# A change to a kernel

A Trainium2 kernel in raw Bass. Each change is traced through the code before it is run; then its result is given, and at the end why.

## The inputs

The reference program's inputs, by name, type and shape:

~~~text
L0_attn_x: float32 [8, 256, 256]
L0_attn_Wq: float32 [256, 256]
L0_attn_bq: float32 [256]
L0_attn_Wk: float32 [64, 256]
L0_attn_bk: float32 [64]
L0_attn_Wv: float32 [64, 256]
L0_attn_bv: float32 [64]
L0_attn_Wo: float32 [256, 256]
L0_attn_bo: float32 [256]
L0_attn_q_gain: float32 [16]
L0_ffn_router_w: float32 [8, 256]
L0_ffn_gate_w: float32 [8, 512, 256]
L0_ffn_up_w: float32 [8, 512, 256]
L0_ffn_down_w: float32 [8, 256, 512]
~~~

## The kernel

This version passes the check below. Parts that the changes do not touch are left out, as marked.

~~~python
from contextlib import ExitStack
import numpy as np
import concourse.bass as bass
from concourse import mybir
F32, F16, BF16 = (mybir.dt.float32, mybir.dt.float16, mybir.dt.bfloat16)
I32 = mybir.dt.int32
ALU, ACT, AX = (mybir.AluOpType, mybir.ActivationFunctionType, mybir.AxisListType)
P = 128
B, S, D = (8, 256, 256)
H, KVH = (16, 4)
HD = D // H
E, I = (8, 512)
# ... lines 13 to 16 left out
BT = 4
BLK = BT * P
KD = D // P
KI = I // P
QKVW = D + 2 * KVH * HD
QK = H + KVH
G = H // KVH
# ... lines 24 to 31 left out
RANGES = {'pre': (3, 3), 'fp': (4, 31), 'wp': (3, 7), 'ff': (4, 35), 'ap': (8, 23), 'qk': (9, 24), 'a3': (10, 25), 'hd': (12, 27), 'pw': (13, 28), 'os': (14, 29), 'op': (15, 30), 'st': (24, 35)}
CUTS = sorted({n for a, b in RANGES.values() for n in (a, b + 1) if n >= 4} | {5, 7})
RUNS = list(zip(CUTS, CUTS[1:]))
def active(n):
    return {f for f, (a, b) in RANGES.items() if a <= n <= b}
class Lane:
    def __init__(self, sem, stage, labels, extra=0):
        self.sem, self.labels = (sem, labels)
# ... lines 40 to 44 left out
    def at(self, n, label):
        return (self.sem, self.value(n, label))
def build(nc, d):
    with ExitStack() as ctx:
        def sb(name, shape, dt):
            return ctx.enter_context(nc.sbuf_tensor(name, shape, dt))
        def sem(name):
            return ctx.enter_context(nc.semaphore(name))
        X = sb('X', [P, NT, D], F32)
        W = sb('W', [P, E, 2, 3, W3], F16)
        room = sb('room', [P, 3 * W3], F32)
# ... lines 56 to 62 stand in the diff
        def part(*shape):
            nonlocal used
            size = int(np.prod(shape))
# ... lines 66 to 73 left out
        HS = sb('HS', [P, 2, 2, KI, BLK], F16)
# ... lines 75 to 85 left out
        RW = sb('RW', [P, KD, E], F32)
        WQKV = sb('WQKV', [P, KD, QKVW], F32)
        WO = sb('WO', [P, KD, D], F32)
# ... lines 89 to 95 left out
        NSIN = sb('NSIN', [P, 2, HD // 2], F32)
        ident = sb('ident', [P, P], F32)
        ident16 = sb('ident16', [P, P], F16)
# ... lines 99 to 105 stand in the diff
        EC = sb('EC', [P, 1], F32)
        PR = sb('PR', [P, E], F32)
        EQ = sb('EQ', [P, E, E], F32)
# ... lines 109 to 121 stand in the diff
        VS = sb('VS', [P, 3, 2, KVH, VW], BF16)
        QT = sb('QT', [P, 2, 2, H // 2, P], F16)
        KT = sb('KT', [P, 2, KVH, 2, 2, P], F16)
        MX = sb('MX', [P, 2, G], F32)
        NB = sb('NB', [P, 2, G], F32)
# ... lines 127 to 129 left out
        OS = sb('OS', [P, D], F32)
        OT = sb('OT', [P, KD, P], F32)
        GB = [ctx.enter_context(nc.psum_tensor(f'G{i}', [P, BLK], F32)) for i in range(2)]
        UB = [ctx.enter_context(nc.psum_tensor(f'U{i}', [P, BLK], F32)) for i in range(2)]
        YB = ctx.enter_context(nc.psum_tensor('YB', [P, BLK], F32))
        BA, BB, BC = (ctx.enter_context(nc.psum_tensor(f'B{c}', [P, BLK], F32)) for c in 'ABC')
# ... lines 136 to 138 left out
        s_w = [sem(f's_w{j}') for j in range(3)]
        s_early = [sem(f's_early{j}') for j in range(3)]
        s_i1, s_i2 = (sem('s_i1'), sem('s_i2'))
# ... lines 142 to 156 stand in the diff
        def steps(eng, body):
            for a, b in RUNS:
                if b - a == 1:
                    body(a, active(a))
# ... lines 161 to 169 left out
        def had(n, act):
            return active(n - 1) if isinstance(n, int) else act
        def pe_gu(eng, n, act, i):
# ... lines 173 to 185 left out
            for j, bank in ((0, GB[i % 2]), (1, UB[i % 2])):
# ... lines 187 to 189 left out
                for k in range(KD):
                    for wl, xl in ((0, 0), (0, 1), (1, 0)):
                        if new and wl == 1 and (k == 0):
                            eng.wait_ge(*L['v_wp'].at(n if h else n - 1, f'lo.{j}.{1 - h}'))
                        mm = eng.matmul(bank[:, :], W[:, e, wl, j, k * I + m * P:k * I + (m + 1) * P], XS16[:, xpar(n), xl, k, :, :].rearrange('p a b -> p (a b)'), start=q == 0, stop=q == 3 * KD - 1)
                        q += 1
            mm.then_inc(L['p_gu'].sem, 1)
        def y_bank(act, i):
            return YB if i % 2 == 0 or act & {'hd', 'pw'} else BC
        def pe_y(eng, n, act, i, bank=None, ks=range(KI)):
# ... lines 200 to 202 left out
            bank = bank or y_bank(act, i)
# ... lines 204 to 213 left out
            for k in ks:
                for hl, wl in ((0, 0), (0, 1), (1, 0)):
                    if m == 0 and wl == 0:
                        eng.wait_ge(*L['g_ff' if hl else 'a_ff'].at(n if h else n - 1, f"{('lo' if hl else 'hi')}{KI * par + k}"))
                    mm = eng.matmul(bank[:, 0:D], HS[:, par, hl, k, m * P:(m + 1) * P], W[:, e, wl, 2, k * D:(k + 1) * D], start=k + hl + wl == 0, stop=k == KI - 1 and hl == 1)
            if ks[-1] == KI - 1:
                mm.then_inc(L['p_y'].sem, 1)
        def pe_tp(eng, lane, ready, n, k_, bank, c):
            eng.wait_ge(*L[ready].at(n, 'xn'))
            for k in range(KD):
                mm = eng.transpose(bank[:, c + k * P:c + (k + 1) * P], LN[k_][4][:, k * P:(k + 1) * P], ident[:, :])
            mm.then_inc(L[lane].sem, 1)
        def pe_lg(eng, n, bank):
            eng.wait_ge(*L['a_xt'].at(n, 'xt'))
            for k in range(KD):
# ... lines 229 to 246 stand in the diff
            eng.wait_ge(*L['v_a3'].at(n, 'klo1'))
            eng.wait_ge(*L['a_a3'].at(n, 'khi1'))
            qs = QS[:, :, :, :].rearrange('p h s c -> p (h s c)')
            ks = KS[:, :, :, :, :].rearrange('p h u s c -> p (h u s c)')
            a16, b16 = (BA[:, :].bitcast(F16), BB[:, :].bitcast(F16))
            for j in range(H // 2):
                mm = eng.transpose(a16[:, j * P:(j + 1) * P], qs[:, j * P:(j + 1) * P], ident16[:, :])
            mm.then_inc(L['p_a3'].sem, 1)
            for j in range(KVH):
                mm = eng.transpose(b16[:, j * P:(j + 1) * P], ks[:, j * P:(j + 1) * P], ident16[:, :])
            mm.then_inc(L['p_a3'].sem, 1)
        def pe_scores(eng, n, act, it):
            par, kv = ((n - 12) // 2 % 2, 2 * (n % 2) + it)
            if it == 0:
                eng.wait_ge(*L['a_a3'].at(n - 1 if 'a3' in act else 25, 'qe'))
                eng.wait_ge(*L['v_a3'].at(n - 1 if 'a3' in act else 25, 'ke1'))
            if it == 0:
# ... lines 264 to 274 stand in the diff
            mm.then_inc(L['p_hd'].sem, 1)
            if it == 0:
# ... lines 277 to 318 stand in the diff
                    o = BC[:, (qt * G + g) * VW:(qt * G + g + 1) * VW]
# ... lines 320 to 333 stand in the diff
                mm = eng.transpose(BB[:, k * P:(k + 1) * P], OS[:, k * P:(k + 1) * P], ident[:, :])
            mm.then_inc(L['p_op'].sem, 1)
# ... lines 336 to 342 stand in the diff
            for k in range(KD):
                mm = eng.matmul(BB[:, D:2 * D], OT[:, k, :], WO[:, k, :], start=k == 0, stop=k == KD - 1)
            mm.then_inc(L['p_op'].sem, 1)
        def pe_body(eng, n, act):
            for p in range(16):
# ... lines 348 to 350 left out
                elif not (isinstance(n, int) and n == 4 and (i < 4)):
                    pe_y(eng, n, act, i)
                if p == 0 and isinstance(n, int) and (n == RANGES['qk'][0]):
                    eng.wait_ge(s_aw, 16 * 11)
                if p == 0 and 'qk' in act:
# ... lines 356 to 363 stand in the diff
                    if 'hd' in act:
                        eng.wait_ge(*L['a_hd'].at(n, 'e0.3'))
# ... lines 366 to 385 stand in the diff
                    if 'hd' in act:
                        eng.wait_ge(*L['a_hd'].at(n, 'e1.3'))
                    elif 'a3' in act:
                        eng.wait_ge(*L['a_a3'].at(n, 'qe'))
                    elif 'ap' in act:
                        eng.wait_ge(*L['a_ap'].at(n, 'xt'))
# ... lines 392 to 399 stand in the diff
            eng.wait_ge(*L['v_ff'].at(n - 1 if i < 2 else n, f'h{(i - 2) % 8}'))
            apart(eng, n - 1 if i < 2 else n)
            eng.activation(TS[:, i % 2, :], GB[i % 2][:, :], ACT.Tanh, scale=TSC[:, e, :]).then_inc(L['a_ff'].sem, 1)
# ... lines 403 to 407 left out
            eng.activation(HS[:, h, 0, m, :], H32[:, i % 2, :], ACT.Copy).then_inc(L['a_ff'].sem, 1)
# ... lines 409 to 418 left out
            eng.activation(EX[:, :], bank[:, 0:E], ACT.Exp, bias=NM[:, 0:1], accum_out=ES[:, 0:1]).then_inc(L['a_rt'].sem, 1)
        def act_wp(eng, n, x, js):
# ... lines 421 to 424 left out
            for j in js:
                eng.activation(W[:, e, 0, j, :], raw[:, j, :], ACT.Copy, scale=SCW[:, j:j + 1]).then_inc(L['a_wp'].sem, 1)
                if j == 2:
                    eng.activation(raw[:, j, :], raw[:, j, :], ACT.Copy, scale=SCW[:, j:j + 1]).then_inc(L['a_wp'].sem, 1)
# ... lines 429 to 435 stand in the diff
                    s, p = (BA[:, g * P:(g + 1) * P], P32[:, 0, g, :])
                else:
                    s = (BB, BC)[g // 2][:, g % 2 * 2 * P:(g % 2 + 1) * 2 * P].rearrange('p (a b) -> p a b', a=2)
# ... lines 439 to 448 stand in the diff
                eng.wait_ge(*L['p_qk'].at(n, 'qkv'))
            eng.activation(LN['a'][5][:, :, :].rearrange('p a b -> p (a b)'), BA[:, D:2 * D], ACT.Copy).then_inc(L['a_ap'].sem, 1)
        def act_a3_hi(eng, n):
            eng.wait_ge(*L['v_a3'].at(n, 'r'))
            eng.wait_ge(*L['p_a3'].at(n - 1, 'kt'))
            q = RA[:, 0:H * HD].rearrange('p (h c) -> p h c', c=HD)
            k = RA[:, H * HD:].rearrange('p (h c) -> p h c', c=HD)
            eng.activation(QS[:, :, 0:4:2, :], q.unsqueeze(2).broadcast_to([P, H, 2, HD]), ACT.Copy).then_inc(L['a_a3'].sem, 1)
            for s in range(2):
                eng.activation(KS[:, :, :, s, :], k.unsqueeze(2).broadcast_to([P, KVH, 2, HD]), ACT.Copy).then_inc(L['a_a3'].sem, 1)
# ... lines 459 to 461 left out
            eng.activation(QT[:, (n - 10) // 2 % 2, n % 2, :, :].rearrange('p a b -> p (a b)'), BA[:, :].bitcast(F16), ACT.Copy).then_inc(L['a_a3'].sem, 1)
# ... lines 463 to 465 left out
            eng.activation(OT[:, :, :].rearrange('p a b -> p (a b)'), BB[:, 0:D], ACT.Copy).then_inc(L['a_op'].sem, 1)
# ... lines 467 to 473 left out
                    eng.activation(EX4[:, :, :], LG4[:, :, :], ACT.Exp).then_inc(L['a_pre'].sem, 1)
# ... lines 475 to 504 left out
            eng.scalar_tensor_tensor(TS[:, i % 2, :], TS[:, i % 2, :], 1.0, GB[i % 2][:, :], ALU.add, ALU.mult).then_inc(L['v_ff'].sem, 1)
# ... lines 506 to 510 left out
            eng.scalar_tensor_tensor(H32[:, i % 2, :], TS[:, i % 2, :], H_C, UB[i % 2][:, :], ALU.mult, ALU.mult).then_inc(L['v_ff'].sem, 1)
# ... lines 512 to 519 left out
            eng.tensor_tensor(WTC[:, h, :], WT[:, blk(n), :, e], CF[:, e, :].broadcast_to([P, BT]), ALU.mult).then_inc(L['v_wc'].sem, 1)
        def dve_y(eng, n, act, i, bank=None):
# ... lines 522 to 527 left out
            eng.scalar_tensor_tensor(x, (bank or y_bank(act, i))[:, 0:D], WTC[:, 1 - h, m:m + 1], x, ALU.mult, ALU.add).then_inc(L['v_y'].sem, 1)
        def dve_ln(eng, n, lane, k, t):
            ST, MV, VE, _, _, _ = LN[k]
# ... lines 531 to 536 left out
        def dve_xn(eng, n, lane, glane, k, t, free):
            _, MV, _, RS, XN, _ = LN[k]
# ... lines 539 to 541 left out
        def dve_split(eng, n):
            XT = LN['f'][5]
# ... lines 544 to 547 left out
            eng.tensor_scalar(XS16[:, par, 0, :, c, :], XT[:, :, :], XS, None, ALU.mult).then_inc(L['v_sp'].sem, 1)
            eng.wait_ge(*L['v_sp'].at(n, 'xh'))
            eng.scalar_tensor_tensor(XS16[:, par, 1, :, c, :], XT[:, :, :], XS, XS16[:, par, 0, :, c, :], ALU.mult, ALU.subtract).then_inc(L['v_sp'].sem, 1)
        def dve_rt1(eng, n, bank):
            eng.wait_ge(*L['p_lg'].at(n, 'lg'))
            eng.tensor_reduce(NM[:, :], bank[:, 0:E], AX.X, ALU.max, negate=True).then_inc(L['v_rt'].sem, 1)
        def dve_rt2(eng, n):
            eng.wait_ge(*L['a_rt'].at(n, 'ex'))
            eng.reciprocal(EC[:, :], ES[:, :]).then_inc(L['v_rt'].sem, 1)
            eng.wait_ge(*L['v_rt'].at(n, 'rc'))
            eng.tensor_scalar(PR[:, :], EX[:, :], EC[:, 0:1], None, ALU.mult).then_inc(L['v_rt'].sem, 1)
# ... lines 559 to 561 left out
            eng.tensor_tensor(EQ[:, :, :], pf, pe, ALU.is_equal).then_inc(L['v_rt'].sem, 1)
            eng.tensor_tensor(GT[:, :, :], pf, pe, ALU.is_gt).then_inc(L['v_rt'].sem, 1)
        def dve_rt3(eng, n):
            eng.wait_ge(*L['g_rt'].at(n, 'bp'))
            eng.tensor_reduce(CUM[:, :], EQ[:, :, :], AX.X, ALU.add).then_inc(L['v_rt'].sem, 1)
            eng.wait_ge(*L['v_rt'].at(n, 'cum'))
            eng.scalar_tensor_tensor(WT[:, n // BT % (NT // BT), n % BT, :], CUM[:, :], TOP_P, PR[:, :], ALU.is_le, ALU.mult).then_inc(L['v_rt'].sem, 1)
# ... lines 569 to 576 left out
                eng.tensor_reduce(MXW[:, j:j + 1], raw[:, j, :], AX.X, ALU.max, apply_absolute_value=True).then_inc(L['v_wp'].sem, 1)
# ... lines 578 to 580 left out
            eng.tensor_scalar(MAW[:, :], MAW[:, :], 1e-30, None, ALU.max).then_inc(L['v_wp'].sem, 1)
            eng.wait_ge(*L['v_wp'].at(n, f'cl{x}'))
            eng.tensor_scalar(PEW[:, :].bitcast(I32), MAW[:, :].bitcast(I32), 2139095040, None, ALU.bitwise_and).then_inc(L['v_wp'].sem, 1)
            eng.wait_ge(*L['v_wp'].at(n, f'pe{x}'))
            eng.reciprocal(SCW[:, :], PEW[:, :]).then_inc(L['v_wp'].sem, 1)
            eng.wait_ge(*L['v_wp'].at(n, f'rc{x}'))
            eng.tensor_scalar(SCW[:, :], SCW[:, :], 2.0 ** WTOP, None, ALU.mult).then_inc(L['v_wp'].sem, 1)
            eng.tensor_scalar(TSC[:, e, :], PEW[:, 0:1], TANH_C, None, ALU.mult).then_inc(L['v_wp'].sem, 1)
            eng.tensor_tensor(GUD[:, :], PEW[:, 0:1], PEW[:, 1:2], ALU.mult).then_inc(L['v_wp'].sem, 1)
            eng.wait_ge(*L['v_wp'].at(n, f'gu{x}'))
            eng.tensor_scalar(CF[:, e, :], GUD[:, :], PEW[:, 2:3], CF_C, ALU.mult, ALU.mult).then_inc(L['v_wp'].sem, 1)
# ... lines 592 to 594 left out
            eng.scalar_tensor_tensor(W[:, e, 1, j, :], loaded(n, x)[:, j, :], SCW[:, j:j + 1], W[:, e, 0, j, :], ALU.mult, ALU.subtract).then_inc(L['v_wp'].sem, 1)
# ... lines 596 to 598 left out
            eng.tensor_tensor(QKV[:, :], BA[:, 0:QKVW], BQKV[:, :], ALU.add).then_inc(L['v_qk'].sem, 1)
        def dve_ss(eng, n):
            eng.wait_ge(*L['g_qk'].at(n, 'sq'))
            eng.tensor_reduce(SS[:, :], SQ[:, :].rearrange('p (h c) -> p h c', c=HD), AX.X, ALU.add).then_inc(L['v_qk'].sem, 1)
            eng.wait_ge(*L['v_qk'].at(n, 'ss'))
            eng.tensor_scalar(MS[:, :], SS[:, :], 1.0 / HD, RMS_EPS, ALU.mult, ALU.add).then_inc(L['v_qk'].sem, 1)
# ... lines 605 to 611 stand in the diff
            eng.tensor_tensor(RB[:, :, a, :], q4[:, :, 1 - a, :], table[:, n % 2, :].unsqueeze(1).broadcast_to([P, QK, HD // 2]), ALU.mult).then_inc(L['v_a3'].sem, 1)
        def dve_r(eng, n):
            eng.wait_ge(*L['v_a3'].at(n, 'rb1'))
            eng.wait_ge(*L['g_a3'].at(n, 'ra'))
            eng.tensor_tensor(RA[:, :], RA[:, :], RB[:, :, :, :].rearrange('p h a c -> p (h a c)'), ALU.add).then_inc(L['v_a3'].sem, 1)
# ... lines 617 to 620 left out
            eng.tensor_tensor(QS[:, :, 1:4:2, :], q.unsqueeze(2).broadcast_to([P, H, 2, HD]), QS[:, :, 0:4:2, :], ALU.subtract).then_inc(L['v_a3'].sem, 1)
            eng.wait_ge(*L['a_a3'].at(n, 'khi1'))
            for s in range(2):
                eng.tensor_tensor(KS[:, :, :, 2 + s, :], k.unsqueeze(2).broadcast_to([P, KVH, 2, HD]), KS[:, :, :, s, :], ALU.subtract).then_inc(L['v_a3'].sem, 1)
        def dve_ke(eng, n, act):
# ... lines 626 to 630 left out
            for h in range(2):
                lo, hi = (h * P // 2, (h + 1) * P // 2)
                eng.tensor_copy(KT[lo:hi, par, :, h, t, :], b16[lo:hi, :, :]).then_inc(L['v_a3'].sem, 1)
        def dve_max(eng, n, it, qt):
            kv = 2 * (n % 2) + it
# ... lines 636 to 638 left out
                eng.tensor_reduce(out, x, AX.X, ALU.max).then_inc(L['v_hd'].sem, 1)
# ... lines 640 to 642 left out
                eng.scalar_tensor_tensor(NB[:, qt, :], MX[:, qt, :], -1.0, AG[:, kv, :], ALU.mult, ALU.mult).then_inc(L['v_hd'].sem, 1)
            if qt == 0:
# ... lines 645 to 648 left out
                bias(0, f'mx{it}.0')
            else:
                top(2)
                bias(1, f'mx{it}.2')
# ... lines 653 to 659 stand in the diff
            eng.reciprocal(RC[:, :], o[:, :, VW - 1]).then_inc(L[lane].sem, 1)
            eng.tensor_reduce(RD[:, :, :], o[:, :, 0:3 * HD].rearrange('p g (s c) -> p g c s', s=3), AX.X, ALU.add).then_inc(L[lane].sem, 1)
        def dve_ob(eng, n, lane, sfx, m, kv):
            eng.wait_ge(*L[lane].at(n, f'rd{sfx}'))
            eng.tensor_tensor(OB[:, (m - 12) // 2 % 2, :, kv, :].rearrange('p t (g c) -> p t g c', c=HD), RD[:, :, :].rearrange('p (t g) c -> p t g c', t=2), RC[:, :].rearrange('p (t g) -> p t g', t=2).unsqueeze(3).broadcast_to([P, 2, G, HD]), ALU.mult).then_inc(L[lane].sem, 1)
# ... lines 665 to 668 left out
            eng.tensor_tensor(x, BB[:, D:2 * D], x, ALU.add).then_inc(L['v_op'].sem, 1)
# ... lines 670 to 702 left out
        def dve_body(eng, n, act):
# ... lines 704 to 706 left out
            for p in range(16):
                i = p // 2
                if p == 0 and 'fp' in act:
                    dve_fp_ready(eng, n, act)
                    dve_ln(eng, n, 'v_ln', 'f', n % NT)
                if p == 0 and 'a3' in act:
                    dve_qn(eng, n)
                if p == 1 and 'qk' in act:
                    dve_qb(eng, n)
# ... lines 716 to 723 stand in the diff
                if p in (3, 11):
                    if 'hd' in act:
# ... lines 726 to 728 left out
                    if 'hd' in act:
                        dve_max(eng, n, p // 8, 1)
                if p == 3 and 'ap' in act:
                    dve_xn(eng, n, 'v_al', 'g_al', 'a', n - 8, 'p_ap')
                if p == 5 and 'a3' in act:
# ... lines 734 to 739 stand in the diff
                    dve_wc(eng, n, act, 0)
                if p == 9 and 'a3' in act:
# ... lines 742 to 749 stand in the diff
                if 'wp' in act and (not (last and p > 7)):
                    if p % 8 == 1:
# ... lines 752 to 768 left out
                if p % 2 == 0:
# ... lines 770 to 775 left out
                    if p in (6, 14) and 'wp' in act and (not (last and p == 14)):
                        dve_wlo(eng, n, p // 8, 1)
                    if p == 2 and 'ap' in act:
                        eng.wait_ge(*L['v_y'].at(n, 'y0'))
# ... lines 780 to 790 stand in the diff
                    dve_wc(eng, n, act, 1)
                if p == 15 and 'fp' in act:
# ... lines 793 to 796 left out
            eng.tensor_tensor(HS[:, h, 1, m, :], H32[:, i % 2, :], HS[:, h, 0, m, :], ALU.subtract).then_inc(L['g_ff'].sem, 1)
        def pool_rs(eng, n, vlane, glane, k):
            _, _, VE, RS, _, _ = LN[k]
# ... lines 800 to 803 left out
            eng.tensor_tensor(EQ[:, :, :], EQ[:, :, :], LOW[:, :, :], ALU.mult).then_inc(L['g_rt'].sem, 1)
            eng.wait_ge(*L['g_rt'].at(n, 'eq'))
            eng.tensor_tensor(EQ[:, :, :], EQ[:, :, :], GT[:, :, :], ALU.add).then_inc(L['g_rt'].sem, 1)
            eng.wait_ge(*L['g_rt'].at(n, 'b'))
            eng.tensor_tensor(EQ[:, :, :], EQ[:, :, :], PR[:, :].unsqueeze(1).broadcast_to([P, E, E]), ALU.mult).then_inc(L['g_rt'].sem, 1)
        def pool_rank4(eng):
            lane = L['g_pre']
            eq = EQ4[:, :, :, :].rearrange('p a b c -> p a (b c)')
# ... lines 812 to 820 left out
            eng.partition_all_reduce(MAW[:, :], MXW[:, :], P, bass.bass_isa.ReduceOp.max).then_inc(L['g_wp'].sem, 1)
        def pool_wlo(eng, n, x):
            e = 2 * (n - 4) + 1 + x
            eng.wait_ge(*L['a_wp'].at(n, f'sc{x}.2'))
            eng.tensor_tensor(W[:, e, 1, 2, :], loaded(n, x)[:, 2, :], W[:, e, 0, 2, :], ALU.subtract).then_inc(L['g_wp'].sem, 1)
        def pool_bo(eng, n):
            eng.wait_ge(*L['v_al'].at(n, 'xn'))
# ... lines 828 to 835 stand in the diff
            eng.tensor_tensor(RR[:, :], MS[:, :], MH[:, :], ALU.pow).then_inc(L['g_qk'].sem, 1)
            eng.wait_ge(*L['g_qk'].at(n, 'rr'))
            eng.tensor_tensor(RR[:, 0:H], RR[:, 0:H], SGN[:, :], ALU.mult).then_inc(L['g_qk'].sem, 1)
        def pool_ra(eng, n):
            eng.wait_ge(*L['v_a3'].at(n, 'qn'))
# ... lines 841 to 843 left out
            eng.tensor_tensor(RA[:, :].rearrange('p (h c) -> p h c', c=c8), QN[:, :].rearrange('p (h c) -> p h c', c=c8), COS[:, n % 2, :].unsqueeze(1).broadcast_to([P, 2 * QK, c8]), ALU.mult).then_inc(L['g_a3'].sem, 1)
# ... lines 845 to 868 left out
        def pool_body(eng, n, act):
            first = isinstance(n, int) and n == 4
            last = isinstance(n, int) and n == 7
            for p in range(16):
                i = p // 2
                if p == 0 and 'fp' in act:
                    pool_rs(eng, n, 'v_ln', 'g_ln', 'f')
                if p == 1 and 'a3' in act:
                    pool_ra(eng, n)
                if 'wp' in act and (not (last and p > 7)):
                    if p % 8 == 3:
# ... lines 880 to 886 stand in the diff
                if first and p == 5:
                    pool_rank4(eng)
                if isinstance(n, int) and p == 0 and (n == RANGES['ap'][0]):
                    eng.wait_ge(s_aw, 16 * 11)
                if isinstance(n, int) and p == 0 and (n == RANGES['qk'][0]):
# ... lines 892 to 895 left out
                if p == 14 and 'fp' in act:
                    pool_rank(eng, n)
                if p % 2 == 1:
                    pool_lo(eng, n, i)
# ... lines 900 to 906 stand in the diff
                    pool_v(eng, n)
        block = ctx.enter_context(nc.Block())
        @block.sync
        def _(eng):
            xt = d['x'].rearrange('(n p) d -> p n d', p=P)
# ... lines 912 to 937 left out
            for e in range(3, E):
                load_next(e)
# ... lines 940 to 952 stand in the diff
                eng.dma_start(d['out'][t, :, :], X[:, t, :]).then_inc(s_st, 16)
            eng.wait_ge(s_st, 16 * NT)
# ... lines 955 to 977 left out
        def _(eng):
            give_credit(eng, 'a_')
            eng.dma_start(RW[:, :, :], d['rw']).then_inc(s_rw, 16)
            for t in range(BT):
                eng.wait_ge(*L['p_pre'].at(3, f'tp{t}'))
                bank = (GB[0], UB[0], GB[1], UB[1])[t][:, 0:D]
# ... lines 984 to 988 left out
        def _(eng):
# ... lines 990 to 994 left out
            def xl(t):
# ... lines 996 to 1012 left out
            lg = YB[:, 0:BT * E].rearrange('p (t e) -> p t e', t=BT)
# ... lines 1014 to 1022 left out
        def _(eng):
# ... lines 1024 to 1026 left out
            for t in range(BT):
                eng.wait_ge(*L['v_pre'].at(3, f'xn{t}'))
                bank = (GB[0], UB[0], GB[1], UB[1])[t]
                for k in range(KD):
                    mm = eng.transpose(bank[:, k * P:(k + 1) * P], XN4[:, t, k * P:(k + 1) * P], ident[:, :])
                mm.then_inc(L['p_pre'].sem, 1)
            for t in range(BT):
                eng.wait_ge(*L['a_pre'].at(3, f'xt{t}'))
                for k in range(KD):
                    mm = eng.matmul(YB[:, t * E:(t + 1) * E], XT4[:, t, k, :], RW[:, k, :], start=k == 0, stop=k == KD - 1)
# ... lines 1037 to 1071 left out
~~~

## The check

Each version is built for the chip and then run in the instruction-level simulator with its race detector on. The run must end, and the outputs must be finite and agree with the reference within bounds. A version can fail by a data race, a semaphore race, a deadlock, NaN or inf, wrong values, a read of memory that it has not written, or a refusal by the build. The simulator fills memory that was never written with NaN and refuses most reads of bytes that still belong to an earlier tile.

## Change 1, to the kernel above

~~~diff
--- before.py
+++ after.py
@@ -56,7 +56,10 @@
         stage = room[:, :].rearrange('p (j w) -> p j w', j=3)
         NP3 = 3 * G * P
         P32 = room[:, 0:NP3].rearrange('p (b g k) -> p b g k', b=3, g=G)
-        PH, PL = (room[:, NP3 + j * NP3 // 2:NP3 + (j + 1) * NP3 // 2].bitcast(F16).rearrange('p (b g k) -> p b g k', b=3, g=G) for j in range(2))
+        PH = room[:, NP3:NP3 + NP3 // 2].bitcast(F16).rearrange('p (b g k) -> p b g k', b=3, g=G)
+        PLT = room[:, NP3 + NP3 // 2:2 * NP3].bitcast(F16).rearrange('p (b g q) -> p b g q', b=3, g=G)
+        PL = room[:, 0:NP3 // 2].bitcast(F16).rearrange('p (b g k) -> p b g k', b=3, g=G)
+        PHT = sb('PHT', [P, 3, G, P], F16)
         early = W[:, E - 2, :, :, :].rearrange('p a j w -> p (a j w)').bitcast(F32).rearrange('p (j w) -> p j w', j=3)
         scratch = W[:, E - 1, :, :, :].rearrange('p a j w -> p (a j w)').bitcast(F32)
         used = 0
@@ -99,7 +102,9 @@
         MB = sb('MB', [P, G, P], F16)
         LOW = sb('LOW', [P, E, E], F32)
         MH = sb('MH', [P, QK], F32)
-        LN = {k: (sb(f'ST{k}', [P, 6], F32), sb(f'MV{k}', [P, 2], F32), sb(f'VE{k}', [P, 1], F32), sb(f'RS{k}', [P, 1], F32), sb(f'XN{k}', [P, D], F32), sb(f'XT{k}', [P, KD, P], F32)) for k in ('f', 'a')}
+        RB = sb('RB', [P, QK, 2, HD // 2], F32)
+        XNa = RB[:, :, :, :].rearrange('p h a c -> p (h a c)')[:, 0:D]
+        LN = {k: (sb(f'ST{k}', [P, 6], F32), sb(f'MV{k}', [P, 2], F32), sb(f'VE{k}', [P, 1], F32), sb(f'RS{k}', [P, 1], F32), sb('XNf', [P, D], F32) if k == 'f' else XNa, sb(f'XT{k}', [P, KD, P], F32)) for k in ('f', 'a')}
         NM = sb('NM', [P, 1], F32)
         EX = sb('EX', [P, E], F32)
         ES = sb('ES', [P, 1], F32)
@@ -109,13 +114,12 @@
         GT = sb('GT', [P, E, E], F32)
         CUM = sb('CUM', [P, E], F32)
         QKV = sb('QKV', [P, QKVW], F32)
-        SQ = sb('SQ', [P, QK * HD], F32)
         SS = sb('SS', [P, QK], F32)
         MS = sb('MS', [P, QK], F32)
         RR = sb('RR', [P, QK], F32)
         QN = sb('QN', [P, QK * HD], F32)
+        SQ = QN
         RA = sb('RA', [P, QK * HD], F32)
-        RB = sb('RB', [P, QK, 2, HD // 2], F32)
         QS = sb('QS', [P, H, 4, HD], F16)
         KS = sb('KS', [P, KVH, 2, 4, HD], F16)
         VR = sb('VR', [P, 2, KVH, HD], F32)
@@ -142,15 +146,18 @@
         s_ag, s_apart = (sem('s_ag'), sem('s_apart'))
         N_I1 = 8
         s_st = sem('s_st')
+        s_thi, s_tlo = (sem('s_thi'), sem('s_tlo'))
         items = range(2)
         L = {}
-        for name, stage_, labels in [('p_gu', 'ff', [f'gu{i}' for i in range(8)]), ('p_y', 'ff', [f'y{i}' for i in range(8)]), ('p_fp', 'fp', ['tp']), ('p_lg', 'fp', ['lg']), ('p_ap', 'ap', ['tp']), ('p_qk', 'qk', ['qkv']), ('p_a3', 'a3', ['qt', 'kt']), ('p_hd', 'hd', ['sa0', 'sb0', 'pt0.0', 'pt0.1', 'pt0.2', 'pv0', 'sa1', 'sb1', 'pt1.0', 'pt1.1', 'pt1.2']), ('p_pw', 'pw', ['pv']), ('p_op', 'op', ['tp', 'mm']), ('a_ff', 'ff', [f'{s}{i}' for i in range(8) for s in ('tanh', 'hi')]), ('a_xt', 'fp', ['xt']), ('a_rt', 'fp', ['ex']), ('a_wp', 'wp', [f'{s}{x}.{j}' for x in items for s, j in (('hi', 0), ('hi', 1), ('hi', 2), ('sc', 2))]), ('a_ap', 'ap', ['xt']), ('a_a3', 'a3', ['qhi', 'khi0', 'khi1', 'qe']), ('a_hd', 'hd', [f'{s}{x}.{i}' for x in items for s, c in (('e', 8), ('h', 3)) for i in range(c)]), ('a_op', 'op', ['ot']), ('p_pre', 'pre', ['tp0', 'tp1', 'tp2', 'tp3', 'lg']), ('a_pre', 'pre', [f'{s}{t}' for t in range(BT) for s in ('xt', 'xh')] + ['ex']), ('v_pre', 'pre', [f'{s}{t}' for s in ('stats', 'aggr') for t in range(BT)] + ['eps'] + [f'{s}{t}' for s in ('xn', 'xl') for t in range(BT)] + ['mx', 'sub', 'sum', 'rc', 'p', 'eq', 'gt', 'cum', 'wt']), ('g_pre', 'pre', ['rs', 'eq', 'b', 'bp']), ('v_ff', 'ff', [f'{s}{i}' for i in range(8) for s in ('t', 'h')]), ('v_y', 'ff', [f'y{i}' for i in range(8)]), ('v_wc', 'ff', ['wc0', 'wc1']), ('v_ln', 'fp', ['stats', 'aggr', 'eps', 'xn']), ('v_sp', 'fp', ['xh', 'xl']), ('v_rt', 'fp', ['mx', 'rc', 'p', 'eq', 'gt', 'cum', 'wt']), ('v_wp', 'wp', [f'{s}{x}' for x in items for s in ('mx.0.', 'mx.1.', 'mx.2.', 'cl', 'pe', 'rc', 'sc', 'tsc', 'gu', 'cf', 'lo.0.', 'lo.1.')]), ('v_al', 'ap', ['stats', 'aggr', 'eps', 'xn']), ('v_qk', 'qk', ['qb', 'ss', 'ms']), ('v_a3', 'a3', ['qn', 'rb0', 'rb1', 'r', 'qlo', 'klo0', 'klo1', 'ke0', 'ke1']), ('v_hd', 'hd', ['mx0.0', 'mx0.1', 'nb0.0', 'mx0.2', 'nb0.1', 'l0.0', 'l0.1', 'l0.2', 'rc0', 'rd0', 'ob0', 'mx1.0', 'mx1.1', 'nb1.0', 'mx1.2', 'nb1.1', 'l1.0', 'l1.1', 'l1.2']), ('v_pw', 'pw', ['rc', 'rd', 'ob']), ('v_op', 'op', ['ad']), ('g_ff', 'ff', [f'lo{i}' for i in range(8)]), ('g_ln', 'fp', ['rs']), ('g_rt', 'fp', ['eq', 'b', 'bp']), ('g_wp', 'wp', [f'{s}{x}' for x in items for s in ('ar', 'lo.2.')]), ('g_al', 'ap', ['rs', 'bo']), ('g_qk', 'qk', ['sq', 'rr', 'sg', 'v1', 'r1', 'v2', 'r2', 'v3']), ('g_a3', 'a3', ['ra']), ('g_os', 'os', ['os']), ('g_hd', 'hd', ['k0.0', 'k0.1', 'k1.0', 'k1.1'])]:
+        for name, stage_, labels in [('p_gu', 'ff', [f'gu{i}' for i in range(8)]), ('p_y', 'ff', [f'y{i}' for i in range(8)]), ('p_fp', 'fp', ['tp']), ('p_lg', 'fp', ['lg']), ('p_ap', 'ap', ['tp']), ('p_qk', 'qk', ['qkv']), ('p_a3', 'a3', ['qt', 'kt']), ('p_hd', 'hd', ['sa0', 'sb0', 'sa1', 'sb1', 'pv0']), ('p_pw', 'pw', ['pv']), ('p_op', 'op', ['tp', 'mm']), ('a_ff', 'ff', [f'{s}{i}' for i in range(8) for s in ('tanh', 'hi')]), ('a_xt', 'fp', ['xt']), ('a_rt', 'fp', ['ex']), ('a_wp', 'wp', [f'{s}{x}.{j}' for x in items for s, j in (('hi', 0), ('hi', 1), ('hi', 2), ('sc', 2))]), ('a_ap', 'ap', ['xt']), ('a_a3', 'a3', ['qhi', 'khi0', 'khi1', 'qe']), ('a_hd', 'hd', [f'{s}{x}.{i}' for x in items for s, c in (('e', 8), ('h', 3)) for i in range(c)]), ('a_op', 'op', ['ot']), ('p_pre', 'pre', ['tp0', 'tp1', 'tp2', 'tp3', 'lg']), ('a_pre', 'pre', [f'{s}{t}' for t in range(BT) for s in ('xt', 'xh')] + ['ex']), ('v_pre', 'pre', [f'{s}{t}' for s in ('stats', 'aggr') for t in range(BT)] + ['eps'] + [f'{s}{t}' for s in ('xn', 'xl') for t in range(BT)] + ['mx', 'sub', 'sum', 'rc', 'p', 'eq', 'gt', 'cum', 'wt']), ('g_pre', 'pre', ['rs', 'eq', 'b', 'bp']), ('v_ff', 'ff', [f'{s}{i}' for i in range(8) for s in ('t', 'h')]), ('v_y', 'ff', [f'y{i}' for i in range(8)]), ('v_wc', 'ff', ['wc0', 'wc1']), ('v_ln', 'fp', ['stats', 'aggr', 'eps', 'xn']), ('v_sp', 'fp', ['xh', 'xl']), ('v_rt', 'fp', ['mx', 'rc', 'p', 'eq', 'gt', 'cum', 'wt']), ('v_wp', 'wp', [f'{s}{x}' for x in items for s in ('mx.0.', 'mx.1.', 'mx.2.', 'cl', 'pe', 'rc', 'sc', 'tsc', 'gu', 'cf', 'lo.0.', 'lo.1.')]), ('v_al', 'ap', ['stats', 'aggr', 'eps', 'xn']), ('v_qk', 'qk', ['qb', 'ss', 'ms']), ('v_a3', 'a3', ['qn', 'rb0', 'rb1', 'r', 'qlo', 'klo0', 'klo1', 'ke0', 'ke1']), ('v_hd', 'hd', ['mx0.0', 'mx0.1', 'nb0.0', 'mx0.2', 'nb0.1', 'l0.0', 'l0.1', 'l0.2', 'mx1.0', 'mx1.1', 'nb1.0', 'mx1.2', 'nb1.1', 'rc0', 'rd0', 'ob0', 'l1.0', 'l1.1', 'l1.2']), ('v_pw', 'pw', ['rc', 'rd', 'ob']), ('v_op', 'op', ['ad']), ('g_ff', 'ff', [f'lo{i}' for i in range(8)]), ('g_ln', 'fp', ['rs']), ('g_rt', 'fp', ['eq', 'b', 'bp']), ('g_wp', 'wp', [f'{s}{x}' for x in items for s in ('ar', 'lo.2.')]), ('g_al', 'ap', ['rs', 'bo']), ('g_qk', 'qk', ['sq', 'rr', 'sg', 'v1', 'r1', 'v2', 'r2', 'v3']), ('g_a3', 'a3', ['ra']), ('g_os', 'os', ['os']), ('g_hd', 'hd', ['k0.0', 'k0.1', 'k1.0', 'k1.1'])]:
             extra = {'p_y': 4, 'v_y': 4, 'a_wp': 4, 'v_wp': 12, 'g_wp': 2}.get(name, 0)
             L[name] = Lane(sem(name), stage_, labels, extra)
         def give_credit(eng, prefix):
             for name, lane in L.items():
                 if name.startswith(prefix):
                     eng.sem_inc(lane.sem, lane.credit)
+        def turned(n, it):
+            return 16 * (2 * (n - 12) + it + 2)
         def apart(eng, n):
             if not isinstance(n, int):
                 eng.sem_inc(s_apart, 1)
@@ -229,18 +236,17 @@
                 mm = eng.matmul(bank[:, 0:E], LN['f'][5][:, k, :], RW[:, k, :], start=k == 0, stop=k == KD - 1)
             mm.then_inc(L['p_lg'].sem, 1)
         def pe_qkv(eng, n, act):
-            if 'hd' in had(n, act):
-                eng.wait_ge(*L['v_hd'].at(n - 1, 'l1.0'))
-            else:
-                eng.wait_ge(*L['a_rt'].at(n - 1, 'ex'))
+            eng.wait_ge(*L['a_rt'].at(n - 1, 'ex'))
             eng.wait_ge(*L['a_ap'].at(n - 1, 'xt'))
             for k in range(KD):
                 mm = eng.matmul(BA[:, 0:QKVW], LN['a'][5][:, k, :], WQKV[:, k, :], start=k == 0, stop=k == KD - 1)
             mm.then_inc(L['p_qk'].sem, 1)
         def pe_a3(eng, n, act):
             if 'hd' in act:
-                eng.wait_ge(*L['v_hd'].at(n, 'l0.0'))
-                eng.wait_ge(*L['v_hd'].at(n, 'l0.1'))
+                eng.wait_ge(*L['a_hd'].at(n, 'e0.7'))
+                eng.wait_ge(*L['a_xt'].at(n, 'xt'))
+                if 'ap' in act:
+                    eng.wait_ge(*L['a_ap'].at(n, 'xt'))
             else:
                 eng.wait_ge(*L['a_ap'].at(n, 'xt'))
                 eng.wait_ge(*L['v_a3'].at(n - 1, 'ke1'))
@@ -264,11 +270,11 @@
                 if 'qk' in act:
                     eng.wait_ge(*L['v_qk'].at(n, 'qb'))
                 else:
-                    eng.wait_ge(*L['v_hd'].at(n - 1, 'l1.0'))
+                    eng.wait_ge(*L['a_rt'].at(n - 1, 'ex'))
             elif 'a3' in act:
                 eng.wait_ge(*L['a_a3'].at(n, 'qe'))
             else:
-                eng.wait_ge(*L['v_hd'].at(n, 'l0.0'))
+                eng.wait_ge(*L['a_xt'].at(n, 'xt'))
             for jj in range(2):
                 eng.matmul(BA[:, jj * 2 * P:(jj + 1) * 2 * P], QT[:, par, 0, 2 * kv + jj, :], KT[:, par, kv, :, 0, :], start=jj == 0, stop=False, skip_group_check=True)
             mm = eng.matmul(BA[:, :], ident16[:, :], MB[:, :, :].rearrange('p a b -> p (a b)'), start=False, stop=True, skip_group_check=True)
@@ -277,42 +283,25 @@
                 if 'op' in act:
                     eng.wait_ge(*L['a_op'].at(n, 'ot'))
                 elif 'hd' in had(n, act):
-                    eng.wait_ge(*L['v_hd'].at(n - 1, 'l1.1'))
+                    eng.wait_ge(*L['a_hd'].at(n - 1, 'e1.7'))
                 else:
                     eng.wait_ge(*L['v_a3'].at(n - 1, 'ke1'))
-                if 'pw' in act:
-                    eng.wait_ge(*L['v_pw'].at(n, 'rd'))
+                if 'hd' in had(n, act):
+                    eng.wait_ge(*L['v_hd'].at(n - 1, 'rd0'))
             else:
                 if 'op' in act:
                     eng.wait_ge(*L['v_op'].at(n, 'ad'))
                 else:
                     eng.wait_ge(*L['v_a3'].at(n, 'ke1'))
-                eng.wait_ge(*L['v_hd'].at(n, 'rd0'))
+                if 'pw' in act:
+                    eng.wait_ge(*L['v_pw'].at(n, 'rd'))
             for jj, bank in ((0, BB), (1, BC)):
                 eng.matmul(bank[:, :], QT[:, par, 1, 2 * kv + jj, :], KT[:, par, kv, :, :, :].rearrange('p a b c -> p (a b c)'), start=True, stop=False, skip_group_check=True)
                 mm = eng.matmul(bank[:, :].rearrange('p (a b) -> p a b', a=2)[:, :, P:2 * P], ident16[:, :], MB[:, 0:2, :], start=False, stop=True, skip_group_check=True)
             mm.then_inc(L['p_hd'].sem, 1)
-        def pe_pt(eng, n, act, it):
-            for b, bank in enumerate((BA, BB, BC)):
-                if b == 0:
-                    eng.wait_ge(*L['g_hd'].at(n, f'k{it}.0'))
-                elif b == 1:
-                    eng.wait_ge(*L['a_hd'].at(n, f'e{it}.7'))
-                else:
-                    eng.wait_ge(*L['g_hd'].at(n, f'k{it}.1'))
-                if b:
-                    eng.wait_ge(*L['a_hd'].at(n, f'e{it}.7'))
-                elif it:
-                    eng.wait_ge(*L['a_rt'].at(n, 'ex'))
-                elif 'ap' in act:
-                    eng.wait_ge(*L['a_ap'].at(n, 'xt'))
-                else:
-                    eng.wait_ge(*L['a_xt'].at(n, 'xt'))
-                for g in range(G):
-                    mm = eng.transpose(bank[:, g * P:(g + 1) * P], P32[:, b, g, :], ident[:, :])
-                mm.then_inc(L['p_hd'].sem, 1)
-        def pe_pv(eng, lane, m, ready, kv):
-            eng.wait_ge(*L['v_hd'].at(m, ready))
+        def pe_pv(eng, lane, m, it, kv):
+            eng.wait_ge(s_thi, turned(m, it))
+            eng.wait_ge(s_tlo, turned(m, it))
             par = (m - 12) // 2 % 3
             for qt in range(2):
                 for g in range(G):
@@ -320,14 +309,14 @@
                     terms = [(0, 0)] if qt == 0 else [(1, 0), (2, 1)]
                     q = 0
                     for b, kt in terms:
-                        for ph in (PH, PL):
+                        for ph in (PHT, PLT):
                             mm = eng.matmul(o, ph[:, b, g, :], VS[:, par, kt, kv, :], start=q == 0, stop=q == 2 * len(terms) - 1)
                             q += 1
             mm.then_inc(L[lane].sem, 1)
         def pe_op_tp(eng, n, act):
             if 'pw' in act:
-                eng.wait_ge(*L['v_hd'].at(n - 1, 'l1.1'))
-            else:
+                eng.wait_ge(*L['a_hd'].at(n - 1, 'e1.7'))
+            if 'op' in had(n, act):
                 eng.wait_ge(*L['v_op'].at(n - 1, 'ad'))
             eng.wait_ge(*L['g_os'].at(n - 1, 'os'))
             for k in range(KD):
@@ -336,7 +325,7 @@
         def pe_op_mm(eng, n, act):
             if 'a3' not in act:
                 if 'hd' in act:
-                    eng.wait_ge(*L['v_hd'].at(n, 'l0.1'))
+                    eng.wait_ge(*L['a_hd'].at(n, 'e0.7'))
                 else:
                     eng.wait_ge(*L['a_op'].at(n, 'ot'))
             eng.wait_ge(*L['a_op'].at(n, 'ot'))
@@ -356,8 +345,12 @@
                     pe_qkv(eng, n, act)
                 if p == 0 and 'op' in act:
                     pe_op_tp(eng, n, act)
-                if p == 1 and 'pw' in act:
-                    pe_pv(eng, 'p_pw', n - 1, 'l1.2', 2 * ((n + 1) % 2) + 1)
+                if p == 6 and 'pw' in act:
+                    if 'hd' in act:
+                        eng.wait_ge(*L['a_hd'].at(n, 'e0.7'))
+                    else:
+                        eng.wait_ge(*L['v_hd'].at(n - 1, 'rd0'))
+                    pe_pv(eng, 'p_pw', n - 1, 1, 2 * ((n + 1) % 2) + 1)
                 if p == 2 and 'hd' in act:
                     pe_scores(eng, n, act, 0)
                 if p == 5 and 'fp' in act:
@@ -366,20 +359,19 @@
                     elif 'qk' in act:
                         eng.wait_ge(*L['v_qk'].at(n, 'qb'))
                     elif 'hd' in had(n, act):
-                        eng.wait_ge(*L['v_hd'].at(n - 1, 'l1.0'))
+                        eng.wait_ge(*L['a_rt'].at(n - 1, 'ex'))
                     elif 'fp' in had(n, act):
                         eng.wait_ge(*L['a_rt'].at(n - 1, 'ex'))
                     pe_tp(eng, 'p_fp', 'v_ln', n, 'f', BA, 0)
                     if 'ap' in act:
                         pe_tp(eng, 'p_ap', 'v_al', n, 'a', BA, D)
-                if p == 6 and 'hd' in act:
-                    pe_pt(eng, n, act, 0)
                 if p == 8 and 'a3' in act:
                     pe_a3(eng, n, act)
                 if p == 8 and 'op' in act:
                     pe_op_mm(eng, n, act)
-                if p == 9 and 'hd' in act:
-                    pe_pv(eng, 'p_hd', n, 'l0.2', 2 * (n % 2))
+                if p == 14 and 'hd' in act:
+                    eng.wait_ge(*L['a_hd'].at(n, 'e1.7'))
+                    pe_pv(eng, 'p_hd', n, 0, 2 * (n % 2))
                 if p == 10 and 'hd' in act:
                     pe_scores(eng, n, act, 1)
                 if p == 13 and 'fp' in act:
@@ -392,8 +384,6 @@
                     else:
                         eng.wait_ge(*L['a_xt'].at(n, 'xt'))
                     pe_lg(eng, n, BA)
-                if p == 14 and 'hd' in act:
-                    pe_pt(eng, n, act, 1)
         def act_tanh(eng, n, i):
             e = n % 4 * 2 + i // 4
             eng.wait_ge(*L['p_gu'].at(n, f'gu{i}'))
@@ -429,7 +419,7 @@
         def act_exps(eng, n, it, qt, heads):
             kv = 2 * (n % 2) + it
             eng.wait_ge(*L['v_hd'].at(n, f'nb{it}.{qt}'))
-            eng.wait_ge(*L['p_hd'].at(n if it else n - 1, 'pt0.2' if it else 'pt1.2'))
+            eng.wait_ge(s_tlo, turned(n, it - 1))
             apart(eng, n if it else n - 1)
             for g in heads:
                 if qt == 0:
@@ -439,10 +429,13 @@
                     p = P32[:, 1:3, g, :]
                 eng.activation(p, s, ACT.Exp, bias=NB[:, qt, g:g + 1], scale=AG[:, kv, g:g + 1]).then_inc(L['a_hd'].sem, 1)
         def act_ph(eng, n, it):
-            eng.wait_ge(*L['p_hd' if it else 'p_pw'].at(n, 'pv0' if it else 'pv'))
-            for b, bank in enumerate((BA, BB, BC)):
-                eng.wait_ge(*L['p_hd'].at(n, f'pt{it}.{b}'))
-                eng.activation(PH[:, b, :, :].rearrange('p a b -> p (a b)'), bank[:, :], ACT.Copy).then_inc(L['a_hd'].sem, 1)
+            eng.wait_ge(s_thi, turned(n, it - 1))
+            for b in range(3):
+                if b == 1:
+                    eng.wait_ge(*L['a_hd'].at(n, f'e{it}.7'))
+                else:
+                    eng.wait_ge(*L['g_hd'].at(n, f'k{it}.{b // 2}'))
+                eng.activation(PH[:, b, :, :].rearrange('p a b -> p (a b)'), P32[:, b, :, :].rearrange('p a b -> p (a b)'), ACT.Copy).then_inc(L['a_hd'].sem, 1)
         def act_ap_xt(eng, n):
             eng.wait_ge(*L['p_ap'].at(n, 'tp'))
             if not (isinstance(n, int) and n == 8):
@@ -605,7 +598,9 @@
         def dve_qn(eng, n):
             eng.wait_ge(*L['g_qk'].at(n - 1, 'sg'))
             eng.tensor_tensor(QN[:, :].rearrange('p (h c) -> p h c', c=HD), QKV[:, 0:QK * HD].rearrange('p (h c) -> p h c', c=HD), RR[:, :].unsqueeze(2).broadcast_to([P, QK, HD]), ALU.mult).then_inc(L['v_a3'].sem, 1)
-        def dve_rb(eng, n, a):
+        def dve_rb(eng, n, a, act):
+            if a == 0 and 'ap' in had(n, act):
+                eng.wait_ge(*L['p_ap'].at(n - 1, 'tp'))
             eng.wait_ge(*L['v_a3'].at(n, 'qn'))
             q4 = QN[:, :].rearrange('p (h a c) -> p h a c', a=2, c=HD // 2)
             table = (SIN, NSIN)[a]
@@ -653,7 +648,9 @@
         def dve_pl(eng, n, it, bs):
             for b in bs:
                 eng.wait_ge(*L['a_hd'].at(n, f'h{it}.{b}'))
-                eng.tensor_tensor(PL[:, b, :, :].rearrange('p a b -> p (a b)'), (BA, BB, BC)[b][:, :], PH[:, b, :, :].rearrange('p a b -> p (a b)'), ALU.subtract).then_inc(L['v_hd'].sem, 1)
+                if b:
+                    eng.wait_ge(*L['v_hd'].at(n, f'l{it}.{b - 1}'))
+                eng.tensor_tensor(PL[:, b, :, :].rearrange('p a b -> p (a b)'), P32[:, b, :, :].rearrange('p a b -> p (a b)'), PH[:, b, :, :].rearrange('p a b -> p (a b)'), ALU.subtract).then_inc(L['v_hd'].sem, 1)
         def dve_sum(eng, n, lane, sfx, plane, plabel):
             o = BC[:, 0:2 * G * VW].rearrange('p (g c) -> p g c', c=VW)
             eng.wait_ge(*L[plane].at(n, plabel))
@@ -716,8 +713,8 @@
                 if p == 1 and 'fp' in act:
                     dve_xn(eng, n, 'v_ln', 'g_ln', 'f', n % NT, 'p_fp')
                 if p == 1 and 'a3' in act:
-                    dve_rb(eng, n, 1)
-                if p == 2 and 'pw' in act:
+                    dve_rb(eng, n, 1, act)
+                if p == 7 and 'pw' in act:
                     dve_sum(eng, n, 'v_pw', '', 'p_pw', 'pv')
                 if p == 2 and 'a3' in act:
                     dve_r(eng, n)
@@ -734,6 +731,9 @@
                     dve_a3_lo(eng, n)
                 if p == 5 and 'qk' in act:
                     dve_ss(eng, n)
+                if p == 15 and 'hd' in act:
+                    dve_sum(eng, n, 'v_hd', '0', 'p_hd', 'pv0')
+                    dve_ob(eng, n, 'v_hd', '0', n, 2 * (n % 2))
                 if p in (7, 15) and 'hd' in act:
                     dve_pl(eng, n, p // 8, (0, 1, 2))
                 if p == 8:
@@ -742,8 +742,6 @@
                     dve_ke(eng, n, act)
                 if p == 9 and 'op' in act:
                     dve_op(eng, n)
-                if p == 10 and 'hd' in act:
-                    dve_sum(eng, n, 'v_hd', '0', 'p_hd', 'pv0')
                 if p == 14 and 'fp' in act:
                     dve_rt1(eng, n, BA)
                     dve_rt2(eng, n)
@@ -780,11 +778,9 @@
                         dve_ln(eng, n, 'v_al', 'a', n - 8)
                     dve_t(eng, n, i)
                     if p == 0 and 'a3' in act:
-                        dve_rb(eng, n, 0)
-                    if p == 2 and 'pw' in act:
+                        dve_rb(eng, n, 0, act)
+                    if p == 8 and 'pw' in act:
                         dve_ob(eng, n, 'v_pw', '', n - 1, 2 * ((n + 1) % 2) + 1)
-                    if p == 10 and 'hd' in act:
-                        dve_ob(eng, n, 'v_hd', '0', n, 2 * (n % 2))
                     dve_h(eng, n, i)
                 if p == 15:
                     dve_y(eng, n, act, 7)
@@ -828,8 +824,10 @@
             apart(eng, n)
             x = X[:, n - 8, :]
             eng.tensor_tensor(x, x, BO[:, :], ALU.add).then_inc(L['g_al'].sem, 1)
-        def pool_sq(eng, n):
+        def pool_sq(eng, n, act):
             eng.wait_ge(*L['v_qk'].at(n, 'qb'))
+            if 'a3' in act:
+                eng.wait_ge(*L['v_a3'].at(n, 'rb1'))
             eng.tensor_tensor(SQ[:, :], QKV[:, 0:QK * HD], QKV[:, 0:QK * HD], ALU.mult).then_inc(L['g_qk'].sem, 1)
         def pool_rr(eng, n):
             eng.wait_ge(*L['v_qk'].at(n, 'ms'))
@@ -880,7 +878,7 @@
                         pool_wp(eng, n, p // 8)
                 if p == 2 and 'ap' in act:
                     pool_rs(eng, n, 'v_al', 'g_al', 'a')
-                if p == 4 and 'os' in act:
+                if p == 10 and 'os' in act:
                     pool_os(eng, n, act)
                 if p == 4 and 'ap' in act:
                     pool_bo(eng, n)
@@ -900,7 +898,7 @@
                 if 'wp' in act and p % 8 == 7 and (not (last and p > 7)):
                     pool_wlo(eng, n, p // 8)
                 if p == 3 and 'qk' in act:
-                    pool_sq(eng, n)
+                    pool_sq(eng, n, act)
                 if p == 7 and 'qk' in act:
                     pool_rr(eng, n)
                 if p == 9 and 'qk' in act:
@@ -940,13 +938,26 @@
             def store(n, t):
                 eng.wait_ge(*L['v_y'].at(n, 'y3'))
                 eng.dma_start(d['out'][t, :, :], X[:, t, :]).then_inc(s_st, 16)
-            for a, b in RUNS:
-                if 'st' in active(a):
-                    if b - a == 1:
-                        store(a, a - 24)
-                    else:
-                        with eng.Fori(a, b) as n:
-                            store(n, n - 24)
+            def turn(n, it):
+                eng.wait_ge(*L['a_hd'].at(n, f'h{it}.2'))
+                if it:
+                    eng.wait_ge(*L['p_hd'].at(n, 'pv0'))
+                else:
+                    eng.wait_ge(*L['p_pw'].at(n, 'pv'))
+                eng.dma_start_transpose(PHT[:, :, :, :].rearrange('p b g q -> p (b g) q'), PH.rearrange('p b g k -> p (b g k)')).then_inc(s_thi, 16)
+                eng.wait_ge(*L['v_hd'].at(n, f'l{it}.2'))
+                eng.dma_start_transpose(PLT[:, :, :, :].rearrange('p b g q -> p (b g) q'), PL.rearrange('p b g k -> p (b g k)')).then_inc(s_tlo, 16)
+            def sp_body(n, act):
+                if 'hd' in act:
+                    turn(n, 0)
+                if 'st' in act:
+                    store(n, n - 24)
+                if 'hd' in act:
+                    turn(n, 1)
+            eng.sem_inc(s_thi, 16)
+            eng.sem_inc(s_tlo, 16)
+            for n in range(RANGES['hd'][0], RANGES['st'][1] + 1):
+                sp_body(n, active(n))
             for m in range(BT):
                 t = NT - BT + m
                 eng.wait_ge(*L['v_y'].at(36, f'y{m}'))
~~~

### Trace

1. The hunks, in order.
   - `PL` moves to room words 0-767, over `P32` (0-1535). `PH` keeps 1536-2303, `PLT` takes 2304-3071, and `PHT` is new.
   - `RB` is declared earlier, and `XNa` is its first 256 words.
   - `SQ = QN`.
   - New `s_thi`, `s_tlo` and `turned`; lanes `p_hd` and `v_hd` are relabelled.
   - PE: new waits in `pe_qkv`, `pe_a3`, `pe_scores`, `pe_op_tp`, `pe_op_mm` (banks BA, BB, BC); `pe_pt` is removed; `pe_pv` moves to p=6 and p=14.
   - ACT: `act_exps` waits on `s_tlo`; `act_ph` reads `P32`.
   - DVE: `dve_rb` gains a wait, `dve_pl` reads `P32`, and the sums and `dve_ob` move.
   - Pool: `pool_sq` gains a wait, and `pool_os` moves to p=10.
   - SP: two DMA transposes per item, unrolled with the stores.

2. Sizes. NP3 = 3·4·128 = 1536 words, so `2 * NP3` = 3072 = 3·W3 with W3 = KD·I = 1024. `PHT` adds 3072 B per partition; `SQ` returns 1280 and `XNa` 1024, a growth of 768 B. The total cannot be formed from the printed lines.

3. Does `PL` destroy `P32` before it is read?
   - b=0 reads words 0-511 and writes 0-255, with element i written at byte 2i and read at byte 4i, so the write trails the read. The Trainium skill's VectorE page gives `tensor_tensor` no two-port mode, so the split-in-halves overlap hazard does not arise.
   - b=1 writes 256-511, which `l.0` read; b=2 writes 512-767, which `l.1` read. Both wait on `l{it}.{b - 1}`.
   - ACT's reads of `P32[b]` are covered by `h{it}.{b}`, and those lie behind `k{it}.0`, `e{it}.7` and `k{it}.1`.
   Closed.

4. Is the room reused safely by the next item? `act_exps(n,1)` waits for `s_tlo` at `turned(n,0)`. The low transpose is issued only after `l0.2`, so DVE's reads of `P32` and `PH` are finished too. `act_ph(n,1)` follows those exps on ACT and also waits `s_thi` at `turned(n,0)` before it rewrites `PH`. The same holds from (n-1,1) to (n,0).

5. Semaphore values. SP adds 16 to each. At n=12, it=0, exps need `turned(12,-1)` = 16, which the credit supplies; the first transpose gives 32 = `turned(12,0)`. At n=20, it=1 the value is 16·19 = 304: 18 earlier half-steps counting the credit, plus its own. The last, `turned(27,1)`, is 512: the credit and 32 transposes cut to 31 further 16s? Counting: items n=12..27 are 16·2 = 32, so the total is 16 + 512 = 528, and `turned(27,1)` = 16·(30+1+2) = 528. The 512 is corrected to 528; likewise at (20,1) 16·(16+3) = 304 is the credit plus 18 items, since (20,1) is the 18th. Consistent.

6. Can two increments meet one wait? The second high transpose waits `h1.2`, and `act_ph(n,1)` had waited for the first one's full count. The second low one waits `l1.2`, behind exps that waited `turned(n,0)`. So one DMA per semaphore is in flight. The DMA page warns that a DMA semaphore should be 0 at first DMA use; the credit departs from that. It is issued by SP itself before any transpose, so 16 has one source. A residual risk stays.

7. `PHT`/`PLT` overwrite. `turn(n,0)` waits `p_pw` `pv` of n, which read item (n-1,1); at n=12 it is a lane one step before its stage, as the replaced `act_ph` wait was. `turn(n,1)` waits `pv0`. The low transpose is behind the same SP wait. Source is 2-byte, 128 partitions, SBUF to SBUF, issued from SP: it meets the DMA page's constraints, and only one stream transposes. The output pattern `p (b g) q` carries exactly what the old PE transposes produced, key on the partition.

8. Bank BC. Scores 0 wait `rd0` of n-1. `pv` at p=6 waits `e0.7`, so scores 0 have been read. Scores 1 wait `v_pw` `rd`; at n=12 there is no `pw`, but `pe_a3` at p=8 had made PE wait `e0.7`. `pv0` at p=14 waits `e1.7`. At n=28 `pv` waits `rd0` of 27. At n=29 `pe_y` returns to BC; all y of n=28 went through YB in turn, and DVE's later y come after `rd` at p=7. The exact wait of `pe_y` is left out.

9. BA and BB. `pe_a3` follows the p=5 transposes into BA and now waits `a_xt` and `a_ap`; BB is covered by `e0.7`. Scores 1 wait `qe`, or `a_xt` at n=26 and 27. Scores 0 and `pe_qkv` wait `a_rt` `ex` of n-1, the last BA reader, with `mx` before it. `pe_op_tp` waits `e1.7` and, where op ran, `ad`. At n=13 and 14 scores 0 wait `e1.7` directly. Closed.

10. Lane order. PE gives sa0, sb0 (p=2), sa1, sb1 (p=10), pv0 (p=14), as listed. DVE gives l0 at 7, mx1 at 11, then rc0, rd0, ob0 ahead of l1 within p=15, since the sum stands before `dve_pl`. It matches the list.

11. `XNa` over `RB`. Within n, `rb0`, `rb1`, `r` (p=0-2) precede `xn` (p=3) on DVE, and the wait for `stats` in `dve_ln` at p=2, behind `r`, covers all three. `rb0` of the next n waits `p_ap` `tp` of n-1 whenever `ap` ran there, n=24 included (`active(23)`). `rb1` comes later on DVE.

12. `SQ` over `QN`. `pool_sq` waits `rb1`, and Pool's own `ra` is covered by `pool_lo`'s wait for `hi1` at p=3, which follows DVE's wait for `ra` in `dve_r`. `dve_ss` reads at p=5; the next `dve_qn` waits `sg`, after `sq`. Closed.

13. Other lifetimes. `dve_ob` at n=16 reuses the OB half that `os` of n=15 reads: PE's `pe_op_tp(16)` waits `g_os` of 15 and precedes `pv0(16)`, on which the sum waits. VS slot 0 is rewritten at n=15, after `qb` of 15, while its last reader is `pv` at p=6 of n=14.

14. Deadlock? Chain for n: exps 0, `e0.7`, pv (p=6), sum (p=7), l0, low transpose, exps 1, `e1.7`, pv0 (p=14), sum (p=15), l1. The previous item's transposes need only n-1 work. `pool_os` at p=10 waits after `dve_ob` at p=8. SP's store between the turns waits only `y3`. No cycle shows; ACT's body order is left out.

15. Forecast: no fault is found in the printed lines. The riskiest access is `PL` written over live `P32`, closed by `eng.wait_ge(*L['v_hd'].at(n, f'l{it}.{b - 1}'))` and the exps' `s_tlo` wait. Remaining doubt lies in the credited DMA semaphores, the builder's view of the 3-D transpose, and unseen body order. A pass is expected.

Verdict before the run: it passes the check (chance of passing: 70 in 100).

### Result

The version passed the check. It also gave the right result on a Trainium2 chip.

## Why change 1 passed

A near version failed with a data race:

~~~text
RaceCondition: Single-core race (core 0)
WRITE(PHT) without proper synchronization with prior op READ(PHT) which is PE instruction #1789, but this WRITE is only synchronized with PE instructions through #1788. The current op is SDMA packets on HWDGE queue of SP (qSPDynamicHW) engines 0,1,2,3,4,5,6,7,8,9,10,11,12,13,14,15 (#41 on engine 0).
Prior Instruction I-10711 :  PE Matmult wait:S[s_tlo]>=32 out=[dt.float32@BC_set:[[512, 128], [1, 49]]] in=[dt.bfloat16@VS_set:[[1176, 128], [1, 49]], dt.float16@PHT_set:[[1536, 128], [1, 128]]] start_tensor_calc=True stop_tensor_calc=False tile_size=(128, 128) tile_position=(0, 0) 
[cut]
~~~

From that version to this one:

~~~diff
--- before.py
+++ after.py
@@ -942,7 +942,7 @@
                 eng.wait_ge(*L['a_hd'].at(n, f'h{it}.2'))
                 if it:
+                    eng.wait_ge(*L['p_hd'].at(n, 'pv0'))
+                else:
                     eng.wait_ge(*L['p_pw'].at(n, 'pv'))
-                else:
-                    eng.wait_ge(*L['p_hd'].at(n - 1, 'pv0'))
                 eng.dma_start_transpose(PHT[:, :, :, :].rearrange('p b g q -> p (b g) q'), PH.rearrange('p b g k -> p (b g k)')).then_inc(s_thi, 16)
                 eng.wait_ge(*L['v_hd'].at(n, f'l{it}.2'))
~~~

The place most easily broken is the reuse of `PHT` and `PLT`. Each has one buffer, and `pe_pv` reads them on PE for every item while SP's transposes refill them. Before `turn(n, it)` overwrites, the previous item's `pe_pv` must be finished. For `it` = 1 that reader is item (n,0), whose last matmul gives `pv0` of `p_hd` at n. For `it` = 0 it is item (n-1,1), whose last matmul gives `pv` of `p_pw` at n. The passing lines wait for exactly these.

The near version waited one reader too early: `turn(n, 1)` on `p_pw` `pv` of n and `turn(n, 0)` on `pv0` of n-1. Its message fits `turn(12, 1)`. The PE read waits `S[s_tlo]>=32`, which is `turned(12, 0)` = 16·(0+0+2), so #1789 is the opening matmul of `pv0` at n=12. The writer, an SP DMA, is ordered only through #1788. `h1.2` cannot help: `act_ph` waits `s_thi`, which shows that the earlier transpose landed and not that PE has read it.

The rule comes from the message and the code: a DMA that overwrites a buffer must be ordered after its last reader. The DMA page of the Trainium skill puts such a wait on the issuing engine. The passing version also gave the right result on the chip; the near version on a chip is not run.

The trace in hindsight. The forecast was right. Step 7 decided it: it paired each `turn` with the `pe_pv` that last read `PHT` and `PLT`, the very pairing that the near version breaks. Step 15 names another access as riskiest.

Step 5 is false in "The last, `turned(27,1)`, is 512" and "cut to 31 further 16s"; 16·(30+1+2) = 528, the credit plus 32 transposes, as the same step then corrects.

Step 9 is false for scores 0 in "Scores 0 and `pe_qkv` wait `a_rt` `ex` of n-1, the last BA reader" wherever `qk` is active: there they wait `v_qk` `qb` of n, which follows `pe_qkv` and its `ex` wait, so BA stays ordered.

The `pool_os` order in step 14 and the VS rewrite in step 13 rest on left-out lines.

The result settles the doubts of step 15: the build takes the transposes' views, no wait cycle appears, and the credited semaphores gave a right result on the chip.

To carry over. When a DMA on another queue takes over filling a single buffer, name for each item the instruction that reads it last, and check that the refill waits for that reader of the immediately preceding item, not the one before it.
